# DLRM tower: start-up loads, pick-phase order, the Gram write-out across two DMA queues, and layer-1 to layer-3 scheduling with per-chunk semaphores

A Trainium2 kernel in raw Bass, reviewed for correctness before it was run.

## The reference

~~~python
import numpy as np
import jax
import jax.numpy as jnp
def _softmax(x, axis=-1):
    return jax.nn.softmax(x, axis=axis)
def _gelu(x):
    return jax.nn.gelu(x, approximate=True)
def _silu(x):
    return jax.nn.silu(x)
def _sigmoid(x):
    return jax.nn.sigmoid(x)
def _layernorm(x, axis=-1, eps=1e-05):
    m = jnp.mean(x, axis=axis, keepdims=True)
    v = jnp.var(x, axis=axis, keepdims=True)
    return (x - m) / jnp.sqrt(v + eps)
def _scatter_add(tgt, idx, src, axis=0):
    return tgt.at[idx].add(src)
def _segment_sum(src, seg, n):
    return jax.ops.segment_sum(src, seg, n)
kernel_name = 'mk_dlrm_tower_d1_rec_r8_bf24d7'
def setup_inputs(seed: int=0):
    np.random.seed(seed)
    _w = jnp.asarray
    def _rec_inputs():
        import jax
        import jax.numpy as jnp
        _tk = jax.random.key(seed)
        ids = jnp.stack([jax.random.randint(jax.random.fold_in(_tk, 200 + f), (512,), 0, v, jnp.int32) for f, v in enumerate([1000, 12500, 1250, 1250, 1250, 1250, 1000, 12500, 1000, 1250, 1000, 1000, 12500, 125000, 12500, 1000, 12500, 1000, 12500, 12500, 1000, 1000, 12500, 1000, 1000, 1250])], axis=1)
        tbl_0 = 0.05 * jax.random.normal(jax.random.fold_in(_tk, 500 + 0), (1000, 128), jnp.float32)
        tbl_1 = 0.05 * jax.random.normal(jax.random.fold_in(_tk, 500 + 1), (12500, 128), jnp.float32)
        tbl_2 = 0.05 * jax.random.normal(jax.random.fold_in(_tk, 500 + 2), (1250, 128), jnp.float32)
        tbl_3 = 0.05 * jax.random.normal(jax.random.fold_in(_tk, 500 + 3), (1250, 128), jnp.float32)
        tbl_4 = 0.05 * jax.random.normal(jax.random.fold_in(_tk, 500 + 4), (1250, 128), jnp.float32)
        tbl_5 = 0.05 * jax.random.normal(jax.random.fold_in(_tk, 500 + 5), (1250, 128), jnp.float32)
        tbl_6 = 0.05 * jax.random.normal(jax.random.fold_in(_tk, 500 + 6), (1000, 128), jnp.float32)
        tbl_7 = 0.05 * jax.random.normal(jax.random.fold_in(_tk, 500 + 7), (12500, 128), jnp.float32)
        tbl_8 = 0.05 * jax.random.normal(jax.random.fold_in(_tk, 500 + 8), (1000, 128), jnp.float32)
        tbl_9 = 0.05 * jax.random.normal(jax.random.fold_in(_tk, 500 + 9), (1250, 128), jnp.float32)
        tbl_10 = 0.05 * jax.random.normal(jax.random.fold_in(_tk, 500 + 10), (1000, 128), jnp.float32)
        tbl_11 = 0.05 * jax.random.normal(jax.random.fold_in(_tk, 500 + 11), (1000, 128), jnp.float32)
        tbl_12 = 0.05 * jax.random.normal(jax.random.fold_in(_tk, 500 + 12), (12500, 128), jnp.float32)
        tbl_13 = 0.05 * jax.random.normal(jax.random.fold_in(_tk, 500 + 13), (125000, 128), jnp.float32)
        tbl_14 = 0.05 * jax.random.normal(jax.random.fold_in(_tk, 500 + 14), (12500, 128), jnp.float32)
        tbl_15 = 0.05 * jax.random.normal(jax.random.fold_in(_tk, 500 + 15), (1000, 128), jnp.float32)
        tbl_16 = 0.05 * jax.random.normal(jax.random.fold_in(_tk, 500 + 16), (12500, 128), jnp.float32)
        tbl_17 = 0.05 * jax.random.normal(jax.random.fold_in(_tk, 500 + 17), (1000, 128), jnp.float32)
        tbl_18 = 0.05 * jax.random.normal(jax.random.fold_in(_tk, 500 + 18), (12500, 128), jnp.float32)
        tbl_19 = 0.05 * jax.random.normal(jax.random.fold_in(_tk, 500 + 19), (12500, 128), jnp.float32)
        tbl_20 = 0.05 * jax.random.normal(jax.random.fold_in(_tk, 500 + 20), (1000, 128), jnp.float32)
        tbl_21 = 0.05 * jax.random.normal(jax.random.fold_in(_tk, 500 + 21), (1000, 128), jnp.float32)
        tbl_22 = 0.05 * jax.random.normal(jax.random.fold_in(_tk, 500 + 22), (12500, 128), jnp.float32)
        tbl_23 = 0.05 * jax.random.normal(jax.random.fold_in(_tk, 500 + 23), (1000, 128), jnp.float32)
        tbl_24 = 0.05 * jax.random.normal(jax.random.fold_in(_tk, 500 + 24), (1000, 128), jnp.float32)
        tbl_25 = 0.05 * jax.random.normal(jax.random.fold_in(_tk, 500 + 25), (1250, 128), jnp.float32)
        _rk = jax.random.fold_in(_tk, 7)
        r_dense_features = -0.000520686 + 1.00062 * jax.random.normal(jax.random.fold_in(_rk, 101), (512, 128), jnp.float32)
        W_top1 = 0.0405887 * jax.random.normal(jax.random.fold_in(_tk, 801), (607, 512), jnp.float32)
        W_top2 = 0.0441942 * jax.random.normal(jax.random.fold_in(_tk, 802), (512, 256), jnp.float32)
        W_top3 = 0.0625 * jax.random.normal(jax.random.fold_in(_tk, 803), (256, 1), jnp.float32)
        b_top1 = jnp.zeros((512,), jnp.float32)
        b_top2 = jnp.zeros((256,), jnp.float32)
        return (r_dense_features, ids, tbl_0, tbl_1, tbl_2, tbl_3, tbl_4, tbl_5, tbl_6, tbl_7, tbl_8, tbl_9, tbl_10, tbl_11, tbl_12, tbl_13, tbl_14, tbl_15, tbl_16, tbl_17, tbl_18, tbl_19, tbl_20, tbl_21, tbl_22, tbl_23, tbl_24, tbl_25, W_top1, b_top1, W_top2, b_top2, W_top3)
    r_dense_features, ids, tbl_0, tbl_1, tbl_2, tbl_3, tbl_4, tbl_5, tbl_6, tbl_7, tbl_8, tbl_9, tbl_10, tbl_11, tbl_12, tbl_13, tbl_14, tbl_15, tbl_16, tbl_17, tbl_18, tbl_19, tbl_20, tbl_21, tbl_22, tbl_23, tbl_24, tbl_25, W_top1, b_top1, W_top2, b_top2, W_top3 = _rec_inputs()
    def _L0_rec_setup():
        import jax, jax.numpy as jnp
        import numpy as np
        NUM_SPARSE = 26
        EMBED_DIM = 128
        BATCH = 2048
        key = jax.random.key(seed)
        k1, k2 = jax.random.split(key)
        dense_features = jax.random.normal(k1, (BATCH, EMBED_DIM), dtype=jnp.float32)
        sparse_features = jax.random.normal(k2, (BATCH, NUM_SPARSE, EMBED_DIM), dtype=jnp.float32)
        return {'dense_features': dense_features, 'sparse_features': sparse_features}
    _L0_rec_all = _L0_rec_setup()
    _L0_rec_in = {k: v for k, v in _L0_rec_all.items() if k in ()}
    del _L0_rec_all
    return {'r_dense_features': r_dense_features, 'ids': ids, 'tbl_0': tbl_0, 'tbl_1': tbl_1, 'tbl_2': tbl_2, 'tbl_3': tbl_3, 'tbl_4': tbl_4, 'tbl_5': tbl_5, 'tbl_6': tbl_6, 'tbl_7': tbl_7, 'tbl_8': tbl_8, 'tbl_9': tbl_9, 'tbl_10': tbl_10, 'tbl_11': tbl_11, 'tbl_12': tbl_12, 'tbl_13': tbl_13, 'tbl_14': tbl_14, 'tbl_15': tbl_15, 'tbl_16': tbl_16, 'tbl_17': tbl_17, 'tbl_18': tbl_18, 'tbl_19': tbl_19, 'tbl_20': tbl_20, 'tbl_21': tbl_21, 'tbl_22': tbl_22, 'tbl_23': tbl_23, 'tbl_24': tbl_24, 'tbl_25': tbl_25, 'W_top1': W_top1, 'b_top1': b_top1, 'W_top2': W_top2, 'b_top2': b_top2, 'W_top3': W_top3}
def reference(r_dense_features, ids, tbl_0, tbl_1, tbl_2, tbl_3, tbl_4, tbl_5, tbl_6, tbl_7, tbl_8, tbl_9, tbl_10, tbl_11, tbl_12, tbl_13, tbl_14, tbl_15, tbl_16, tbl_17, tbl_18, tbl_19, tbl_20, tbl_21, tbl_22, tbl_23, tbl_24, tbl_25, W_top1, b_top1, W_top2, b_top2, W_top3):
    import jax
    import jax.numpy as jnp
    def _L0_rec_ref(dense_features, sparse_features):
        import jax, jax.numpy as jnp
        import numpy as np
        NUM_SPARSE = 26
        EMBED_DIM = 128
        BATCH = 2048
        F = NUM_SPARSE + 1
        combined = jnp.concatenate([dense_features[:, None, :], sparse_features], axis=1)
        interactions = jnp.einsum('bfd,bgd->bfg', combined, combined)
        iu, ju = jnp.triu_indices(F, k=1)
        interactions_flat = interactions[:, iu, ju]
        return jnp.concatenate([dense_features, interactions_flat], axis=1)
    e = jnp.stack([tbl_0[ids[:, 0]], tbl_1[ids[:, 1]], tbl_2[ids[:, 2]], tbl_3[ids[:, 3]], tbl_4[ids[:, 4]], tbl_5[ids[:, 5]], tbl_6[ids[:, 6]], tbl_7[ids[:, 7]], tbl_8[ids[:, 8]], tbl_9[ids[:, 9]], tbl_10[ids[:, 10]], tbl_11[ids[:, 11]], tbl_12[ids[:, 12]], tbl_13[ids[:, 13]], tbl_14[ids[:, 14]], tbl_15[ids[:, 15]], tbl_16[ids[:, 16]], tbl_17[ids[:, 17]], tbl_18[ids[:, 18]], tbl_19[ids[:, 19]], tbl_20[ids[:, 20]], tbl_21[ids[:, 21]], tbl_22[ids[:, 22]], tbl_23[ids[:, 23]], tbl_24[ids[:, 24]], tbl_25[ids[:, 25]]], axis=1)
    z = _L0_rec_ref(r_dense_features, e)
    z = z.reshape(z.shape[0], -1)
    h = jnp.concatenate([z, r_dense_features], axis=1)
    h = jnp.maximum(h @ W_top1 + b_top1, 0.0)
    h = jnp.maximum(h @ W_top2 + b_top2, 0.0)
    y = h @ W_top3
    return y
_drawn_inputs = setup_inputs
def setup_inputs(seed=0):
    import zlib
    import numpy as np
    out = dict(_drawn_inputs(seed))
    spreads = {'b_top1': (0.0, 0.1), 'b_top2': (0.0, 0.1)}
    factors = {}
    for name, (base, spread) in spreads.items():
        noise = np.random.default_rng([zlib.crc32(name.encode()), seed]).standard_normal(out[name].shape)
        drawn = base * np.exp(spread * noise) if base else spread * noise
        out[name] = jnp.asarray(drawn.astype(out[name].dtype))
    for name, factor in factors.items():
        out[name] = (out[name] * factor).astype(out[name].dtype)
    return out
~~~

## The kernel before

This version passed the check below.

~~~python
from contextlib import ExitStack
import concourse.bass as bass
from concourse import mybir
F32 = mybir.dt.float32
F32R = mybir.dt.float32r
I32 = mybir.dt.int32
ALU = mybir.AluOpType
ACT = mybir.ActivationFunctionType
P = 128
QUAD = 32
SLOTS_PER_BANK = 4
GROUP = P // QUAD
GROUPS_PER_BANK = 4
BLOCK_BANKS = 2
BLOCK = GROUPS_PER_BANK * BLOCK_BANKS
PICK_CHUNKS = 8
MAX_PICKED = 8
def dlrm_tower(nc, dense, ids, pick_ids, pick_tables, tables, w_pairs, w_dense, b1, w2, b2, w3, out):
    B, D = dense.shape
    NG = len(tables)
    NP, V, _ = pick_tables.shape
    PV = V // PICK_CHUNKS
    SLOTS = 1 + NG
    NF = SLOTS + NP
    ND = (NF - 1) // 2
    NW = NF + ND
    KP, KC, H1 = w_pairs.shape
    FC = NF // KC
    H2 = w2.shape[1]
    N1, N2 = H1 // P, H2 // P
    TILES = B // P
    QUARTETS = [list(range(s, min(s + SLOTS_PER_BANK, SLOTS))) for s in range(0, SLOTS, SLOTS_PER_BANK)]
    NQ = len(QUARTETS)
    BLOCKS = P // (GROUP * BLOCK)
    assert D == P and B == 512 and NF % 2 == 1 and NF <= QUAD and KP == FC * ND
    assert V % PICK_CHUNKS == 0 and PV <= P and NP % 2 == 0 and TILES % 2 == 0
    gram_dram = [nc.dram_tensor(f"gram_dram{i}", (NF, NW, P), F32, kind="Internal").ap() for i in range(2)]
    with ExitStack() as ctx:
        def sb(name, shape, dt=F32):
            return ctx.enter_context(nc.sbuf_tensor(name, shape, dt))
        def psum(name, shape):
            return ctx.enter_context(nc.psum_tensor(name, shape, F32))
        def sem(name):
            return ctx.enter_context(nc.semaphore(name))
        table = [sb(f"table{i}", [PV, PICK_CHUNKS, D]) for i in range(2)]
        table_hi = [sb(f"table_hi{i}", [PV, PICK_CHUNKS, D], F32R) for i in range(2)]
        table_lo = [sb(f"table_lo{i}", [PV, PICK_CHUNKS, D], F32R) for i in range(2)]
        wanted = [sb(f"wanted{i}", [PV, B], I32) for i in range(2)]
        row_number = sb("row_number", [PV, PICK_CHUNKS])
        distance = sb("distance", [PV, B])
        row_negated = sb("row_negated", [PV, 1])
        onehot = [sb(f"onehot{i}", [PV, PICK_CHUNKS, B], F32R) for i in range(2)]
        picked_t = sb("picked_t", [P, NP, B])
        ids_sb = sb("ids_sb", [P, TILES, NG], I32)
        rows = [sb(f"rows{i}", [P, SLOTS, D]) for i in range(2)]
        identity = sb("identity", [P, P])
        feat_t = [sb(f"feat_t{i}", [P, P, QUAD]) for i in range(2)]
        dense_t = sb("dense_t", [P, TILES, P])
        gram = [sb(f"gram{i}", [NF, NF, P]) for i in range(2)]
        pairs = [sb(f"pairs{i}", [KP, KC, P]) for i in range(2)]
        w_pairs_sb = sb("w_pairs_sb", [KP, KC, H1])
        w_dense_sb = sb("w_dense_sb", [P, 2, H1])
        w_dense_sum = sb("w_dense_sum", [P, H1])
        w2_sb = sb("w2_sb", [P, N1, H2])
        w3_sb = sb("w3_sb", [P, N2])
        b1_sb = sb("b1_sb", [P, N1])
        b2_sb = sb("b2_sb", [P, N2])
        h1 = sb("h1", [P, N1, P])
        h2 = sb("h2", [P, N2, P])
        y_all = sb("y_all", [1, B])
        transposed_ps = [psum(f"transposed_ps{i}", [P, SLOTS_PER_BANK, P]) for i in range(2)]
        gram_ps = [psum(f"gram_ps{i}", [P, BLOCK_BANKS, 512]) for i in range(2)]
        h1_ps = psum("h1_ps", [P, B])
        h2_ps = psum("h2_ps", [P, B])
        picked_ps = [h1_ps, h2_ps]
        table_loaded = [sem(f"table_loaded{i}") for i in range(2)]
        wanted_loaded = [sem(f"wanted_loaded{i}") for i in range(2)]
        row_number_made = sem("row_number_made")
        hi_made = sem("hi_made")
        lo_made = sem("lo_made")
        onehot_made = sem("onehot_made")
        row_negated_made = sem("row_negated_made")
        distance_made = sem("distance_made")
        last_onehot_made = sem("last_onehot_made")
        picked = sem("picked")
        picked_copied = sem("picked_copied")
        picked_placed = sem("picked_placed")
        ids_loaded = sem("ids_loaded")
        dense_loaded = [sem(f"dense_loaded{i}") for i in range(2)]
        weights_loaded = sem("weights_loaded")
        identity_zeroed = sem("identity_zeroed")
        identity_made = sem("identity_made")
        gathered = [[sem(f"gathered{i}_{f}") for f in range(NG)] for i in range(2)]
        transposed = sem("transposed")
        evacuated = sem("evacuated")
        pads_zeroed = sem("pads_zeroed")
        weights_summed = sem("weights_summed")
        dense_t_made = sem("dense_t_made")
        gram_done = sem("gram_done")
        gram_copied = sem("gram_copied")
        gram_written = sem("gram_written")
        pairs_read = [sem(f"pairs_read{i}") for i in range(2)]
        layer1_done = sem("layer1_done")
        layer2_done = sem("layer2_done")
        layer3_done = sem("layer3_done")
        h1_made = sem("h1_made")
        h2_made = sem("h2_made")
        y_made = sem("y_made")
        out_written = sem("out_written")
        def wait_after_first(engine, semaphore, count):
            if not isinstance(count, int) or count > 0:
                engine.wait_ge(semaphore, count)
        block = ctx.enter_context(nc.Block())
        N_WEIGHT_DMAS = 6
        @block.sync
        def _(sp):
            def load_table(kk, i):
                k = 2 * kk + i
                wait_after_first(sp, lo_made, k - 1)
                wait_after_first(sp, last_onehot_made, k - 1)
                sp.dma_start(wanted[i][:], pick_ids[bass.ds(k, 1), :].to_broadcast([PV, B])).then_inc(wanted_loaded[i], 16)
                sp.dma_start(table[i][:], pick_tables[bass.ds(k, 1), :, :].rearrange(
                    "o (p c) d -> p (o c) d", c=PICK_CHUNKS)).then_inc(table_loaded[i], 16)
            def load_dense(t):
                if t > 1:
                    sp.wait_ge(transposed, NQ * (t - 2) + 1)
                sp.dma_start(rows[t % 2][:, 0, :], dense[t * P:(t + 1) * P, :]).then_inc(dense_loaded[t % 2], 16)
            sp.dma_start(ids_sb[:], ids.rearrange("(t p) f -> p t f", p=P)).then_inc(ids_loaded, 16)
            load_table(0, 0)
            load_table(0, 1)
            load_dense(0)
            load_dense(1)
            with sp.Fori(1, NP // 2) as kk:
                load_table(kk, 0)
                load_table(kk, 1)
            sp.dma_start(w_pairs_sb[:], w_pairs).then_inc(weights_loaded, 16)
            sp.dma_start(w_dense_sb[:], w_dense).then_inc(weights_loaded, 16)
            sp.dma_start(w2_sb[:], w2.rearrange("(c p) n -> p c n", p=P)).then_inc(weights_loaded, 16)
            sp.dma_start(w3_sb[:], w3).then_inc(weights_loaded, 16)
            sp.dma_start(b1_sb[:], b1).then_inc(weights_loaded, 16)
            sp.dma_start(b2_sb[:], b2).then_inc(weights_loaded, 16)
            for t in range(TILES):
                i = t % 2
                if t + 2 < TILES:
                    load_dense(t + 2)
                sp.wait_ge(gram_copied, BLOCKS * (t + 1))
                sp.dma_start(gram_dram[i][:, 0:NF, :], gram[i][:, :, :]).then_inc(gram_written, 16)
                sp.dma_start(gram_dram[i][:, NF:NW, :], gram[i][:, 0:ND, :]).then_inc(gram_written, 16)
                sp.wait_ge(gram_written, 32 * (t + 1))
                for c in range(KC):
                    src = bass.AP(tensor=gram_dram[i].tensor, offset=gram_dram[i].offset + (c * FC * (NW + 1) + 1) * P,
                                  ap=[[(NW + 1) * P, FC], [P, ND], [1, P]])
                    sp.dma_start(pairs[i][:, c, :], src).then_inc(pairs_read[i], 16)
            sp.wait_ge(y_made, TILES)
            sp.dma_start(out, y_all[:]).then_inc(out_written, 16)
            sp.wait_ge(out_written, 16)
        @block.gpsimd
        def _(pool):
            pool.iota(row_number[:], [[1, PICK_CHUNKS]], base=0, channel_multiplier=PICK_CHUNKS,
                      allow_small_or_imprecise_dtypes=True).then_inc(row_number_made, 1)
            pool.memset(identity[:], 0.0).then_inc(identity_zeroed, 1)
            pool.wait_ge(identity_zeroed, 1)
            pool.affine_select(out=identity[:], in_=identity[:], compare_op=ALU.not_equal, fill=1.0, base=0,
                               pattern=[[-1, P]], channel_multiplier=1).then_inc(identity_made, 1)
            pool.wait_ge(ids_loaded, 16)
            for t in range(TILES):
                for f in range(NG):
                    q = (f + 1) // SLOTS_PER_BANK
                    if t > 1 and (f == 0 or (f + 1) % SLOTS_PER_BANK == 0):
                        pool.wait_ge(transposed, NQ * (t - 2) + q + 1)
                    pool.indirect_dma_start(
                        rows[t % 2][:, f + 1, :], None, tables[f],
                        bass.IndirectOffsetOnAxis(ap=ids_sb[:, t, f:f + 1], axis=0)).then_inc(gathered[t % 2][f], 16)
        @block.tensor
        def _(pe):
            def pick(kk, i):
                k = 2 * kk + i
                wait_after_first(pe, picked_copied, k - 1)
                pe.wait_ge(hi_made, k + 1)
                for c in range(PICK_CHUNKS):
                    if c < PICK_CHUNKS - 1:
                        pe.wait_ge(onehot_made, (PICK_CHUNKS - 1) * k + c + 1)
                    else:
                        pe.wait_ge(last_onehot_made, k + 1)
                    nc.tensor.matmul(picked_ps[i][:], table_hi[i][:, c, :], onehot[i][:, c, :], start=c == 0, stop=False)
                pe.wait_ge(lo_made, k + 1)
                for c in range(PICK_CHUNKS):
                    last = nc.tensor.matmul(picked_ps[i][:], table_lo[i][:, c, :], onehot[i][:, c, :],
                                            start=False, stop=c == PICK_CHUNKS - 1)
                last.then_inc(picked, 1)
            def transpose_quartet(t, q):
                m = NQ * t + q
                if m > 1:
                    pe.wait_ge(evacuated, m - 1)
                for n, slot in enumerate(QUARTETS[q]):
                    if slot == 0:
                        pe.wait_ge(dense_loaded[t % 2], 16 * (t // 2 + 1))
                    else:
                        pe.wait_ge(gathered[t % 2][slot - 1], 16 * (t // 2 + 1))
                    last = nc.tensor.transpose(transposed_ps[m % 2][:, n, :], rows[t % 2][:, slot, :], identity[:])
                last.then_inc(transposed, 1)
            def gram_block(t, k):
                if k == 0:
                    pe.wait_ge(evacuated, NQ * (t + 1))
                    pe.wait_ge(picked_placed, t + 2)
                if BLOCKS * t + k > 1:
                    pe.wait_ge(gram_copied, BLOCKS * t + k - 1)
                for g in range(BLOCK):
                    s = GROUP * (BLOCK * k + g)
                    bank, r = divmod(g, GROUPS_PER_BANK)
                    last = nc.tensor.matmul(
                        gram_ps[k % 2][:, bank, r * GROUP * NF:(r + 1) * GROUP * NF],
                        feat_t[t % 2][:, s:s + GROUP, :], feat_t[t % 2][:, s:s + GROUP, 0:NF], start=True, stop=True)
                last.then_inc(gram_done, 1)
            def layer1(t):
                pe.wait_ge(dense_t_made, t + 1)
                pe.wait_ge(pairs_read[t % 2], 16 * KC * (t // 2 + 1))
                for n in range(N1):
                    cols = slice(n * P, (n + 1) * P)
                    nc.tensor.matmul(h1_ps[:, cols], w_dense_sum[:, cols], dense_t[:, t, :], start=True, stop=False)
                    for c in range(KC):
                        last = nc.tensor.matmul(h1_ps[:, cols], w_pairs_sb[:, c, cols], pairs[t % 2][:, c, :],
                                                start=False, stop=c == KC - 1)
                last.then_inc(layer1_done, 1)
            def layer2(t):
                pe.wait_ge(h1_made, t + 1)
                if t > 0:
                    pe.wait_ge(y_made, t)
                for m in range(N2):
                    for n in range(N1):
                        last = nc.tensor.matmul(h2_ps[:, m * P:(m + 1) * P], w2_sb[:, n, m * P:(m + 1) * P],
                                                h1[:, n, :], start=n == 0, stop=n == N1 - 1)
                last.then_inc(layer2_done, 1)
            def layer3(t):
                pe.wait_ge(h2_made, t + 1)
                for m in range(N2):
                    last = nc.tensor.matmul(h2_ps[0:1, N2 * P:(N2 + 1) * P], w3_sb[:, m:m + 1], h2[:, m, :],
                                            start=m == 0, stop=m == N2 - 1)
                last.then_inc(layer3_done, 1)
            pick(0, 0)
            pick(0, 1)
            with pe.Fori(1, NP // 2 - 1) as kk:
                pick(kk, 0)
                pick(kk, 1)
            pe.wait_ge(identity_made, 1)
            for q in range(NQ):
                transpose_quartet(0, q)
            pick(NP // 2 - 1, 0)
            pick(NP // 2 - 1, 1)
            pe.wait_ge(pads_zeroed, 2)
            for t in range(TILES):
                if t > 1:
                    layer2(t - 2)
                gram_block(t, 0)
                if t > 1:
                    layer3(t - 2)
                gram_block(t, 1)
                if t + 1 < TILES:
                    transpose_quartet(t + 1, 0)
                gram_block(t, 2)
                if t + 1 < TILES:
                    transpose_quartet(t + 1, 1)
                gram_block(t, 3)
                if t + 1 < TILES:
                    transpose_quartet(t + 1, 2)
                if t == 1:
                    pe.wait_ge(weights_loaded, 16 * N_WEIGHT_DMAS)
                    pe.wait_ge(weights_summed, 1)
                if t > 0:
                    layer1(t - 1)
                if t + 1 < TILES:
                    for q in range(3, NQ):
                        transpose_quartet(t + 1, q)
            layer2(TILES - 2)
            layer3(TILES - 2)
            layer1(TILES - 1)
            layer2(TILES - 1)
            layer3(TILES - 1)
        @block.vector
        def _(dve):
            def prepare_pick(kk, i):
                k = 2 * kk + i
                wait_after_first(dve, picked, k - 1)
                dve.wait_ge(wanted_loaded[i], 16 * (kk + 1))
                for c in range(PICK_CHUNKS - 1):
                    dve.tensor_scalar(onehot[i][:, c, :], wanted[i][:], row_number[:, c:c + 1], None,
                                      ALU.is_equal).then_inc(onehot_made, 1)
                dve.wait_ge(hi_made, k + 1)
                dve.tensor_tensor(table_lo[i][:], table[i][:], table_hi[i][:].bitcast(F32), ALU.subtract).then_inc(lo_made, 1)
            def place_picked(t, first, end):
                dve.tensor_copy(feat_t[t % 2][:, :, SLOTS + first:SLOTS + end].rearrange("d s f -> d f s"),
                                picked_t[:, first:end, t * P:(t + 1) * P]).then_inc(picked_placed, 1)
            def copy_dense(t):
                dve.wait_ge(evacuated, NQ * t + 1)
                dve.tensor_copy(dense_t[:, t, :], feat_t[t % 2][:, :, 0]).then_inc(dense_t_made, 1)
            dve.wait_ge(row_number_made, 1)
            dve.tensor_scalar(row_negated[:], row_number[:, PICK_CHUNKS - 1:PICK_CHUNKS], -1.0, None, ALU.mult).then_inc(row_negated_made, 1)
            prepare_pick(0, 0)
            dve.memset(feat_t[0][:, :, NF:QUAD], 0.0).then_inc(pads_zeroed, 1)
            dve.memset(feat_t[1][:, :, NF:QUAD], 0.0).then_inc(pads_zeroed, 1)
            prepare_pick(0, 1)
            with dve.Fori(1, NP // 2) as kk:
                prepare_pick(kk, 0)
                prepare_pick(kk, 1)
            copy_dense(0)
            dve.wait_ge(picked_copied, NP - 2)
            place_picked(0, 0, NP - 2)
            dve.wait_ge(picked_copied, NP)
            place_picked(0, NP - 2, NP)
            dve.wait_ge(weights_loaded, 16 * N_WEIGHT_DMAS)
            dve.tensor_tensor(w_dense_sum[:], w_dense_sb[:, 0, :], w_dense_sb[:, 1, :], ALU.add).then_inc(weights_summed, 1)
            for t in range(1, TILES):
                if t > 1:
                    dve.wait_ge(gram_done, BLOCKS * (t - 1))
                    dve.wait_ge(dense_t_made, t - 1)
                place_picked(t, 0, NP)
                for q, slots in enumerate(QUARTETS):
                    m = NQ * t + q
                    dve.wait_ge(transposed, m + 1)
                    dve.tensor_copy(feat_t[t % 2][:, :, slots[0]:slots[-1] + 1].rearrange("d s f -> d f s"),
                                    transposed_ps[m % 2][:, 0:len(slots), :]).then_inc(evacuated, 1)
                copy_dense(t)
        @block.scalar
        def _(act):
            def high_part(kk, i):
                act.wait_ge(table_loaded[i], 16 * (kk + 1))
                nc.scalar.copy(table_hi[i][:], table[i][:]).then_inc(hi_made, 1)
            def last_onehot(kk, i):
                k = 2 * kk + i
                wait_after_first(act, last_onehot_made, k)
                act.wait_ge(wanted_loaded[i], 16 * (kk + 1))
                nc.scalar.activation(distance[:], wanted[i][:], ACT.Abs, bias=row_negated[:]).then_inc(distance_made, 1)
                act.wait_ge(distance_made, k + 1)
                nc.scalar.activation(onehot[i][:, PICK_CHUNKS - 1, :], distance[:], ACT.Relu, bias=1.0,
                                     scale=-1.0).then_inc(last_onehot_made, 1)
            def copy_picked(k, i):
                act.wait_ge(picked, k + 1)
                nc.scalar.copy(picked_t[:, bass.ds(k, 1), :], picked_ps[i][:]).then_inc(picked_copied, 1)
            def copy_gram(t, k):
                act.wait_ge(gram_done, BLOCKS * t + k + 1)
                ps = gram_ps[k % 2][:, :, 0:GROUPS_PER_BANK * GROUP * NF].rearrange(
                    "p b (r s g) -> p b r s g", r=GROUPS_PER_BANK, s=GROUP)
                to = gram[t % 2][:, :, GROUP * BLOCK * k:GROUP * BLOCK * (k + 1)].rearrange(
                    "f g (b r s) -> f b r s g", b=BLOCK_BANKS, s=GROUP)
                for s in range(GROUP):
                    last = nc.scalar.copy(to[:, :, :, s, :], ps[QUAD * s:QUAD * s + NF, :, :, s, :])
                last.then_inc(gram_copied, 1)
            def relu1(t):
                act.wait_ge(layer1_done, t + 1)
                for n in range(N1):
                    last = nc.scalar.activation(h1[:, n, :], h1_ps[:, n * P:(n + 1) * P], ACT.Relu, bias=b1_sb[:, n:n + 1])
                last.then_inc(h1_made, 1)
            def relu2(t):
                act.wait_ge(layer2_done, t + 1)
                for m in range(N2):
                    last = nc.scalar.activation(h2[:, m, :], h2_ps[:, m * P:(m + 1) * P], ACT.Relu, bias=b2_sb[:, m:m + 1])
                last.then_inc(h2_made, 1)
            def copy_y(t):
                act.wait_ge(layer3_done, t + 1)
                nc.scalar.copy(y_all[:, t * P:(t + 1) * P], h2_ps[0:1, N2 * P:(N2 + 1) * P]).then_inc(y_made, 1)
            act.wait_ge(row_negated_made, 1)
            last_onehot(0, 0)
            high_part(0, 0)
            last_onehot(0, 1)
            high_part(0, 1)
            with act.Fori(0, NP // 2 - 1) as kk:
                for i in range(2):
                    copy_picked(2 * kk + i, i)
                    high_part(kk + 1, i)
                    last_onehot(kk + 1, i)
            for q, slots in enumerate(QUARTETS):
                act.wait_ge(transposed, q + 1)
                nc.scalar.copy(feat_t[0][:, :, slots[0]:slots[-1] + 1].rearrange("d s f -> d f s"),
                               transposed_ps[q % 2][:, 0:len(slots), :]).then_inc(evacuated, 1)
            copy_picked(NP - 2, 0)
            copy_picked(NP - 1, 1)
            act.wait_ge(weights_loaded, 16 * N_WEIGHT_DMAS)
            for t in range(TILES):
                if t > 1:
                    relu2(t - 2)
                copy_gram(t, 0)
                if t > 1:
                    copy_y(t - 2)
                for k in range(1, BLOCKS):
                    copy_gram(t, k)
                if t > 0:
                    relu1(t - 1)
            relu2(TILES - 2)
            copy_y(TILES - 2)
            relu1(TILES - 1)
            relu2(TILES - 1)
            copy_y(TILES - 1)
def kernel(**inputs):
    import numpy as np
    import concourse.bacc as bacc
    from concourse.bass_utils import run_bass_kernel_spmd
    ids = np.asarray(inputs["ids"])
    dense = np.ascontiguousarray(inputs["r_dense_features"])
    B, NS = ids.shape
    D = dense.shape[1]
    NF = NS + 1
    ND = (NF - 1) // 2
    KC = 3
    tables = [np.asarray(inputs[f"tbl_{n}"]) for n in range(NS)]
    picked = [n for n in range(NS) if tables[n].shape[0] == 1000][:MAX_PICKED]
    gathered = [n for n in range(NS) if n not in picked]
    feature = np.array([0] + [n + 1 for n in gathered + picked])
    first, second = np.triu_indices(NF, k=1)
    row_of = np.zeros((NF, NF), np.int64)
    row_of[first, second] = row_of[second, first] = D + np.arange(len(first))
    f = np.arange(NF)[:, None]
    order = row_of[feature[f], feature[(f + 1 + np.arange(ND)[None, :]) % NF]].reshape(KC, -1)
    w1 = np.asarray(inputs["W_top1"])
    arrays = {
        "dense": dense,
        "ids": np.ascontiguousarray(ids[:, gathered]),
        "pick_ids": np.ascontiguousarray(ids[:, picked].T),
        "pick_tables": np.stack([tables[n] for n in picked]),
        "w_pairs": np.ascontiguousarray(w1[order].transpose(1, 0, 2)),
        "w_dense": np.ascontiguousarray(np.stack([w1[:D], w1[D + len(first):]], axis=1)),
        "b1": np.ascontiguousarray(np.asarray(inputs["b_top1"]).reshape(-1, P).T),
        "w2": np.ascontiguousarray(inputs["W_top2"]),
        "b2": np.ascontiguousarray(np.asarray(inputs["b_top2"]).reshape(-1, P).T),
        "w3": np.ascontiguousarray(np.asarray(inputs["W_top3"]).reshape(-1, P).T),
    }
    for n in gathered:
        arrays[f"tbl_{n}"] = np.ascontiguousarray(tables[n])
    nc = bacc.Bacc("TRN2", target_bir_lowering=False, num_devices=1)
    ap = {n: nc.dram_tensor(n, a.shape, mybir.dt.from_np(a.dtype), kind="ExternalInput").ap()
          for n, a in arrays.items()}
    out = nc.dram_tensor("out", (1, B), F32, kind="ExternalOutput").ap()
    dlrm_tower(nc, ap["dense"], ap["ids"], ap["pick_ids"], ap["pick_tables"], [ap[f"tbl_{n}"] for n in gathered],
               ap["w_pairs"], ap["w_dense"], ap["b1"], ap["w2"], ap["b2"], ap["w3"], out)
    result = run_bass_kernel_spmd(nc, [arrays], core_ids=[0])
    return result.results[0]["out"].reshape(B, 1)
~~~

## The change

The change shortens the start and tail of the kernel. ScalarE's queue now loads the first pick table and its ids, and ScalarE negates the row number itself. The repeated Gram columns go out on that same queue beside SyncE's main Gram write. Layer 1 runs its dense products before any pair data has arrived, then waits chunk by chunk, with all four output column blocks open in one PSUM bank. The second tile's layers 2 and 3 move behind the last tile's Gram blocks, and the last pick preparations are interleaved with tile 0's evacuation.

~~~diff
--- before.py
+++ after.py
@@ -97,10 +97,11 @@
         weights_summed = sem("weights_summed")
         dense_t_made = sem("dense_t_made")
         gram_done = sem("gram_done")
         gram_copied = sem("gram_copied")
-        gram_written = sem("gram_written")
-        pairs_read = [sem(f"pairs_read{i}") for i in range(2)]
+        gram_written = [sem(f"gram_written{i}") for i in range(2)]
+        repeats_written = [sem(f"repeats_written{i}") for i in range(2)]
+        pairs_read = [[sem(f"pairs_read{i}_{c}") for c in range(KC)] for i in range(2)]
         layer1_done = sem("layer1_done")
         layer2_done = sem("layer2_done")
         layer3_done = sem("layer3_done")
         h1_made = sem("h1_made")
@@ -125,9 +126,8 @@
                 if t > 1:
                     sp.wait_ge(transposed, NQ * (t - 2) + 1)
                 sp.dma_start(rows[t % 2][:, 0, :], dense[t * P:(t + 1) * P, :]).then_inc(dense_loaded[t % 2], 16)
             sp.dma_start(ids_sb[:], ids.rearrange("(t p) f -> p t f", p=P)).then_inc(ids_loaded, 16)
-            load_table(0, 0)
             load_table(0, 1)
             load_dense(0)
             load_dense(1)
             with sp.Fori(1, NP // 2) as kk:
@@ -143,15 +143,15 @@
                 i = t % 2
                 if t + 2 < TILES:
                     load_dense(t + 2)
                 sp.wait_ge(gram_copied, BLOCKS * (t + 1))
-                sp.dma_start(gram_dram[i][:, 0:NF, :], gram[i][:, :, :]).then_inc(gram_written, 16)
-                sp.dma_start(gram_dram[i][:, NF:NW, :], gram[i][:, 0:ND, :]).then_inc(gram_written, 16)
-                sp.wait_ge(gram_written, 32 * (t + 1))
+                sp.dma_start(gram_dram[i][:, 0:NF, :], gram[i][:, :, :]).then_inc(gram_written[i], 16)
+                sp.wait_ge(gram_written[i], 16 * (t // 2 + 1))
+                sp.wait_ge(repeats_written[i], 16 * (t // 2 + 1))
                 for c in range(KC):
                     src = bass.AP(tensor=gram_dram[i].tensor, offset=gram_dram[i].offset + (c * FC * (NW + 1) + 1) * P,
                                   ap=[[(NW + 1) * P, FC], [P, ND], [1, P]])
-                    sp.dma_start(pairs[i][:, c, :], src).then_inc(pairs_read[i], 16)
+                    sp.dma_start(pairs[i][:, c, :], src).then_inc(pairs_read[i][c], 16)
             sp.wait_ge(y_made, TILES)
             sp.dma_start(out, y_all[:]).then_inc(out_written, 16)
             sp.wait_ge(out_written, 16)
         @block.gpsimd
@@ -213,15 +213,18 @@
                         feat_t[t % 2][:, s:s + GROUP, :], feat_t[t % 2][:, s:s + GROUP, 0:NF], start=True, stop=True)
                 last.then_inc(gram_done, 1)
             def layer1(t):
                 pe.wait_ge(dense_t_made, t + 1)
-                pe.wait_ge(pairs_read[t % 2], 16 * KC * (t // 2 + 1))
                 for n in range(N1):
                     cols = slice(n * P, (n + 1) * P)
-                    nc.tensor.matmul(h1_ps[:, cols], w_dense_sum[:, cols], dense_t[:, t, :], start=True, stop=False)
-                    for c in range(KC):
+                    nc.tensor.matmul(h1_ps[:, cols], w_dense_sum[:, cols], dense_t[:, t, :],
+                                     start=n == 0, stop=False, skip_group_check=True)
+                for c in range(KC):
+                    pe.wait_ge(pairs_read[t % 2][c], 16 * (t // 2 + 1))
+                    for n in range(N1):
+                        cols = slice(n * P, (n + 1) * P)
                         last = nc.tensor.matmul(h1_ps[:, cols], w_pairs_sb[:, c, cols], pairs[t % 2][:, c, :],
-                                                start=False, stop=c == KC - 1)
+                                                start=False, stop=c == KC - 1, skip_group_check=True)
                 last.then_inc(layer1_done, 1)
             def layer2(t):
                 pe.wait_ge(h1_made, t + 1)
                 if t > 0:
@@ -248,13 +251,13 @@
             pick(NP // 2 - 1, 0)
             pick(NP // 2 - 1, 1)
             pe.wait_ge(pads_zeroed, 2)
             for t in range(TILES):
-                if t > 1:
-                    layer2(t - 2)
+                if t == 2:
+                    layer2(0)
                 gram_block(t, 0)
-                if t > 1:
-                    layer3(t - 2)
+                if t == 2:
+                    layer3(0)
                 gram_block(t, 1)
                 if t + 1 < TILES:
                     transpose_quartet(t + 1, 0)
                 gram_block(t, 2)
@@ -265,8 +268,11 @@
                     transpose_quartet(t + 1, 2)
                 if t == 1:
                     pe.wait_ge(weights_loaded, 16 * N_WEIGHT_DMAS)
                     pe.wait_ge(weights_summed, 1)
+                if t == 3:
+                    layer2(1)
+                    layer3(1)
                 if t > 0:
                     layer1(t - 1)
                 if t + 1 < TILES:
                     for q in range(3, NQ):
@@ -292,13 +298,12 @@
                                 picked_t[:, first:end, t * P:(t + 1) * P]).then_inc(picked_placed, 1)
             def copy_dense(t):
                 dve.wait_ge(evacuated, NQ * t + 1)
                 dve.tensor_copy(dense_t[:, t, :], feat_t[t % 2][:, :, 0]).then_inc(dense_t_made, 1)
+            for i in range(2):
+                dve.memset(feat_t[i][:, :, NF:QUAD], 0.0).then_inc(pads_zeroed, 1)
             dve.wait_ge(row_number_made, 1)
-            dve.tensor_scalar(row_negated[:], row_number[:, PICK_CHUNKS - 1:PICK_CHUNKS], -1.0, None, ALU.mult).then_inc(row_negated_made, 1)
             prepare_pick(0, 0)
-            dve.memset(feat_t[0][:, :, NF:QUAD], 0.0).then_inc(pads_zeroed, 1)
-            dve.memset(feat_t[1][:, :, NF:QUAD], 0.0).then_inc(pads_zeroed, 1)
             prepare_pick(0, 1)
             with dve.Fori(1, NP // 2) as kk:
                 prepare_pick(kk, 0)
                 prepare_pick(kk, 1)
@@ -357,33 +362,49 @@
                 last.then_inc(h2_made, 1)
             def copy_y(t):
                 act.wait_ge(layer3_done, t + 1)
                 nc.scalar.copy(y_all[:, t * P:(t + 1) * P], h2_ps[0:1, N2 * P:(N2 + 1) * P]).then_inc(y_made, 1)
+            act.dma_start(wanted[0][:], pick_ids[0:1, :].to_broadcast([PV, B])).then_inc(wanted_loaded[0], 16)
+            act.dma_start(table[0][:], pick_tables[0].rearrange("(p c) d -> p c d", c=PICK_CHUNKS)).then_inc(table_loaded[0], 16)
+            act.wait_ge(row_number_made, 1)
+            nc.scalar.activation(row_negated[:], row_number[:, PICK_CHUNKS - 1:PICK_CHUNKS], ACT.Copy,
+                                 scale=-1.0).then_inc(row_negated_made, 1)
             act.wait_ge(row_negated_made, 1)
+            high_part(0, 0)
             last_onehot(0, 0)
-            high_part(0, 0)
+            high_part(0, 1)
             last_onehot(0, 1)
-            high_part(0, 1)
-            with act.Fori(0, NP // 2 - 1) as kk:
+            with act.Fori(0, NP // 2 - 2) as kk:
                 for i in range(2):
                     copy_picked(2 * kk + i, i)
                     high_part(kk + 1, i)
                     last_onehot(kk + 1, i)
+            copy_picked(NP - 4, 0)
+            copy_picked(NP - 3, 1)
+            high_part(NP // 2 - 1, 0)
+            last_onehot(NP // 2 - 1, 0)
             for q, slots in enumerate(QUARTETS):
                 act.wait_ge(transposed, q + 1)
                 nc.scalar.copy(feat_t[0][:, :, slots[0]:slots[-1] + 1].rearrange("d s f -> d f s"),
                                transposed_ps[q % 2][:, 0:len(slots), :]).then_inc(evacuated, 1)
+            high_part(NP // 2 - 1, 1)
+            last_onehot(NP // 2 - 1, 1)
             copy_picked(NP - 2, 0)
             copy_picked(NP - 1, 1)
             act.wait_ge(weights_loaded, 16 * N_WEIGHT_DMAS)
             for t in range(TILES):
-                if t > 1:
-                    relu2(t - 2)
+                if t == 2:
+                    relu2(0)
                 copy_gram(t, 0)
-                if t > 1:
-                    copy_y(t - 2)
+                if t == 2:
+                    copy_y(0)
                 for k in range(1, BLOCKS):
                     copy_gram(t, k)
+                act.wait_ge(gram_copied, BLOCKS * (t + 1))
+                act.dma_start(gram_dram[t % 2][:, NF:NW, :], gram[t % 2][:, 0:ND, :]).then_inc(repeats_written[t % 2], 16)
+                if t == 3:
+                    relu2(1)
+                    copy_y(1)
                 if t > 0:
                     relu1(t - 1)
             relu2(TILES - 2)
             copy_y(TILES - 2)
~~~

## The check

The check is the build for the chip, then a run in the instruction-level simulator with its race detector on. The run must end, and the outputs must be finite and agree with the reference within bounds. The ways it can end:

A. it passes
B. a data race: two accesses to the same memory (SBUF, PSUM or DRAM) that nothing orders, a PSUM bank conflict among them
C. a semaphore race: a wait that different increments can meet, or an increment or clear that is not ordered with a wait and can change what the wait sees
D. deadlock or hang: instructions wait on each other for ever, whether the build finds the cycle, the simulator stops, or the run times out
E. NaN or inf turns up in an output or on the way
F. wrong values: finite, but they differ from the reference by more than the check allows
G. a read of memory that was never written or still holds another tile's data, or an access out of bounds
H. the build refuses the kernel: no space, an operand or instruction that the hardware rules do not allow, or a check of the builder such as low-precision accumulation
I. the chip stops the program with an error

## The review, before the run

Sizes: NP=8, NG=18, SLOTS=19, NF=27, ND=13, NW=40, KC=3, NQ=5, TILES=4, BLOCKS=4, N1=4, N2=2.

**Layer 1 in one bank (least trusted).** `h1_ps` is [128, 512] fp32, exactly one 2 KiB bank. Four column groups are open together, and only `start=n == 0` clears. The Trainium skill's PSUM page says a first matmul clears the written bits of the whole bank over the quadrants it writes. All four outputs cover 128 partitions, so blocks 1 to 3 find clear bits and overwrite, and the pair matmuls then accumulate. No second start falls inside the group, and `skip_group_check=True` covers the simulator's group check. The order of additions per output is unchanged.

**`h1_ps` reuse.** The dense matmuls now run before any `pairs_read` wait. As before the change, another wait must protect relu1's reads.
- layer1(1) follows layer2(0), which waits `h1_made` 1.
- layer1(2) follows layer2(1), which waits 2.
- layer1(3) follows layer2(2), which waits 3.
- layer1(0) follows gram_block(0,0), whose `picked_placed` wait of 2 implies all eight `picked_copied`.

**Layers 2 and 3.** PE at t=3 runs gram 0..3, layer2(1), layer3(1), layer1(2). ACT runs copy_gram 0..3, relu2(1), copy_y(1), relu1(2). The orders match and no cycle forms. `h1` is rewritten by relu1(2) only after relu2(1) saw `layer2_done` 2. `h2_ps` is guarded by `pe.wait_ge(y_made, t)`.

**Gram write-out.** ACT waits `gram_copied` at 4(t+1) before its DMA, so its own copies have landed. SP waits `gram_written[i]` and `repeats_written[i]` at 16(t//2+1) before the pair reads. The two writes cover columns 0:27 and 27:40 of each row, which are disjoint though interleaved in DRAM. They are on different queues now, so a detector using bounding ranges could object; element ranges do not overlap.

**Reuse of `gram[i]`, `gram_dram[i]`, `pairs[i]` at t+2.** ACT executes relu1(t) in trip t+1. That needs layer1(t), which needs all three `pairs_read[i][c]`, which follow both Gram writes. copy_gram(t+2) and ACT's next DMA come later. SP's next write waits on copies that also come later. Each split semaphore has one DMA outstanding, and its next increment follows the previous wait.

**First table load on ACT.** `wanted_loaded[0]` and `table_loaded[0]` take 16 from ACT's queue and later 16s from SP's. SP's k=2 load waits `lo_made` 1 and `last_onehot_made` 1. Those imply that DVE and ACT passed their waits for 16 on both semaphores, so increments cannot mix. SP's remaining `load_table(0, 1)` has count 0 and correctly no wait. The shapes [125,512] and [125,8,128] match.

**Pick tail.** ACT's loop has two trips: it copies picks 0..3 and prepares 2..5. It then copies 4 and 5, prepares 6, evacuates five quartets, prepares 7, and copies 6 and 7. PE runs picks 0..5, the transposes, then 6 and 7. copy_picked(5) needs `picked` 6, available before the transposes. Preparation 6 needs loads gated by `lo_made` 5 and `last_onehot_made` 5, both already reached. DVE may stall for `hi_made` 8 until evacuation ends, but the tile-0 evacuation does not need DVE. `table_hi[1]` and `onehot[1]` are rewritten only after `picked` reached 6.

**Small pieces.** `row_negated` is ACT Copy with scale -1.0 and is waited on before its use as bias; the ScalarE page gives func(scale·in+bias). `row_number_made` is waited on by both readers. The pad memsets are still covered by `pads_zeroed` 2. About 80 semaphores are in use, below the 256 on the core, of which some are reserved. The final waits on `y_made` 4 and `out_written` are unchanged.

No suspicion stays open with numbers. What remains is how the tools treat the open column groups and the cross-queue DRAM writes.

Chances: A 0.87, B 0.04, C 0.02, D 0.02, E 0.005, F 0.02, G 0.01, H 0.01, I 0.005.

Forecast: A

## The result

The version passed the check.

## An earlier try

An earlier version of this change failed with a semaphore race:

~~~text
SemaphoreRace: Activation (I-1298) increments semaphore 163:gram_written from 48 to 64 and is not ordered after SP (I-105)'s wait for it >= 32, which can be met by SP (I-103) (incremented it to 16), Activation (I-1276) (incremented it to 32) and also by Activation (I-1276) (incremented it to 32) and this update: on hardware the wait may pass after either.
~~~

From that version to this one:

~~~diff
--- before.py
+++ after.py
@@ -98,7 +98,8 @@
         dense_t_made = sem("dense_t_made")
         gram_done = sem("gram_done")
         gram_copied = sem("gram_copied")
-        gram_written = sem("gram_written")
+        gram_written = [sem(f"gram_written{i}") for i in range(2)]
+        repeats_written = [sem(f"repeats_written{i}") for i in range(2)]
         pairs_read = [[sem(f"pairs_read{i}_{c}") for c in range(KC)] for i in range(2)]
         layer1_done = sem("layer1_done")
         layer2_done = sem("layer2_done")
@@ -143,8 +144,9 @@
                 if t + 2 < TILES:
                     load_dense(t + 2)
                 sp.wait_ge(gram_copied, BLOCKS * (t + 1))
-                sp.dma_start(gram_dram[i][:, 0:NF, :], gram[i][:, :, :]).then_inc(gram_written, 16)
-                sp.wait_ge(gram_written, 32 * (t + 1))
+                sp.dma_start(gram_dram[i][:, 0:NF, :], gram[i][:, :, :]).then_inc(gram_written[i], 16)
+                sp.wait_ge(gram_written[i], 16 * (t // 2 + 1))
+                sp.wait_ge(repeats_written[i], 16 * (t // 2 + 1))
                 for c in range(KC):
                     src = bass.AP(tensor=gram_dram[i].tensor, offset=gram_dram[i].offset + (c * FC * (NW + 1) + 1) * P,
                                   ap=[[(NW + 1) * P, FC], [P, ND], [1, P]])
@@ -398,7 +400,7 @@
                 for k in range(1, BLOCKS):
                     copy_gram(t, k)
                 act.wait_ge(gram_copied, BLOCKS * (t + 1))
-                act.dma_start(gram_dram[t % 2][:, NF:NW, :], gram[t % 2][:, 0:ND, :]).then_inc(gram_written, 16)
+                act.dma_start(gram_dram[t % 2][:, NF:NW, :], gram[t % 2][:, 0:ND, :]).then_inc(repeats_written[t % 2], 16)
                 if t == 3:
                     relu2(1)
                     copy_y(1)
~~~

## Which parts matter

Each of these was run through the same check:

- the change without its part at lines 269 to 300 (from `if t > 0:`) of the kernel before: failed with a data race ("RaceCondition: Single-core race (core 0) / WRITE(row_negated) without proper synchronization with prior op WRITE(row_negated) which is DVE instruction #1, but this WRITE is only synchronized with DVE instructions through #0. / Prior Instruction I-1024 : DVE TensorScalarPtr wait:S[row_number_made]>=1 out=[dt.float32@row_negated_set:[[1, 125], [1, 1]]] in=[dt.float32@row_number_set+7:[[8, 125], [1, 1]], -1] op0=AluOpType.mult reverse0=False op1=AluOpType.bypass reverse1=False apply_transpose=False is_tensor_scalar_addr=False is_scalar_tensor_tensor=False i")

## Why

The version passed. Two runs bear directly on it. The other points rest on the code or on a skill page.

**Completion semaphores of the Gram write-out.** The earlier try let SyncE and ScalarE both add 16 to one `gram_written`, with SyncE waiting for `32 * (t + 1)`. A wait for 32 can only be trip 0's.
- ScalarE issues one such DMA per trip, so its update to 32 was its first.
- Its next one, in trip 1, stands in the code before `relu1(0)`. Nothing therefore made it follow SyncE's wait.
- Two ScalarE increments could thus meet a wait meant for one write from each queue. The tool names this: "on hardware the wait may pass after either".

The only change from that try to the passing version is the split by issuer and by parity. The split is therefore what cleared the report.

With the split, the next increment of `repeats_written[0]` comes in trip 2.
- `relu1(0)`, in trip 1, waits for `layer1_done` 1.
- That needs PE's `pe.wait_ge(pairs_read[t % 2][c], 16 * (t // 2 + 1))` on all three chunks.
- SyncE issues those reads only after `sp.wait_ge(repeats_written[i], 16 * (t // 2 + 1))`.

The same chain protects `gram[i]`, `gram_dram[i]` and `pairs[i]` when they are used again. A split by issuer alone would leave ScalarE's trip-1 increment unordered with trip 0's wait (not run).

**`row_negated` has one writer.** ScalarE now computes it. The run without the part that also drops VectorE's multiply failed with "WRITE(row_negated) without proper synchronization with prior op WRITE(row_negated) which is DVE instruction #1". That part also holds the `if t == 3:` calls of `layer2(1)` and `layer3(1)` on PE. The run stopped at the race, so it says nothing about those calls.

**First load on another queue.** `wanted_loaded[0]` and `table_loaded[0]` are also incremented from two queues. SyncE's load for k=2 first waits for `lo_made` 1 and `last_onehot_made` 1. By then VectorE and ScalarE have both passed their waits for 16. Without those waits this would be the earlier try's fault again (not run).

**Four open groups in one bank.** `h1_ps` fills one 2 KiB bank. Within one `layer1` call, only the dense matmul with `n == 0` has `start` set and clears it. The Trainium skill's "PSUM — Partial Sum Buffer" states that such a matmul clears the written bits of the whole bank in the quadrants it writes. Blocks 1 to 3 then overwrite, and later pair matmuls add. With `start=True` on every dense matmul, each would clear the earlier blocks' bits. Blocks 0 to 2 would lose their dense part at the first pair matmul (not run).

**Moved layers.** At t=3, PE runs `layer2(1)` after `gram_block(3, 3)`, and ScalarE runs `relu2(1)` after its four copies. Suppose ScalarE had kept `relu2(1)` at the head of trip 3, before `copy_gram(3, 0)`. PE's `gram_block(3, 2)`, which stands before `layer2(1)`, waits for `gram_copied` 13, and only 12 would exist. ScalarE would wait for `layer2_done` 2, and both would stop (not run).

**Not settled.** No run shows whether `skip_group_check=True` is required, whether a single SyncE-only `gram_written` would do, or how much time is gained.

## On a chip

No chip run is shown, and the pass says nothing about speed. The four groups that share the `h1_ps` bank rely on the bank-wide clear that the PSUM page reports as measured on trn2; that page adds that a mistake there gives wrong numbers and no error.

## The review in hindsight

The forecast was right. The deciding step was the reuse paragraph: "Each split semaphore has one DMA outstanding, and its next increment follows the previous wait." It rests on the chain from `relu1(t)` through `layer1(t)` to all three `pairs_read[i][c]`, and a next increment ordered after the previous wait is exactly what the earlier try lacked.

The check of `wanted_loaded[0]` and `table_loaded[0]` was of the same kind and was closed with the right waits, `lo_made` 1 and `last_onehot_made` 1. The bank argument for `h1_ps` named the one clearing matmul and gave a wait for each reuse.

One real gap: on `row_negated` the review checked the new ScalarE instruction and its wait, but never said that VectorE's old write had gone. The left-out run shows that this removal was needed. The removed `dve.tensor_scalar(row_negated[:], ...)` line in the diff would have shown it.

## What to carry to other kernels

When DMAs of one stage are split over two queues, check whether the next trip's increment from either queue can come before the wait for this trip. A total such as 32 can then be met by the wrong pair. A semaphore per queue and per buffer keeps the counts apart, but check still that the next increment of each one is ordered after the previous wait on it. When an initialisation moves to another engine, check that the old writer is gone. When several accumulation groups stay open in one PSUM bank over the same 32-partition quadrants, check that no matmul after the first of them clears the bank, and that the groups use disjoint columns.
